# A change to a kernel

A Trainium2 kernel in Tile. Each change is traced through the code before it is run; then its result is given, and at the end why.

## The inputs

From the reference program:

~~~python
kernel_name = 'mk_conv_seq_d2_conv_nchw256_7e3a4a'
~~~

The reference program's inputs, by name, type and shape:

~~~text
x: float32 [2, 256, 64, 64]
L0_conv_mask: float32 [2, 1, 32, 32]
L0_conv_Wq: float32 [256, 256]
L0_conv_bq: float32 [256]
L0_conv_Wk: float32 [256, 256]
L0_conv_bk: float32 [256]
L0_conv_Wv: float32 [256, 256]
L0_conv_bv: float32 [256]
L0_conv_Wf: float32 [256, 512]
L0_conv_bf: float32 [256]
L1_conv_qkv_w: float32 [256, 768]
L1_conv_qkv_b: float32 [768]
L1_conv_out_w: float32 [256, 256]
L1_conv_out_b: float32 [256]
L1_conv_ca_w1: float32 [256, 64]
L1_conv_ca_b1: float32 [64]
L1_conv_ca_w2: float32 [64, 256]
L1_conv_ca_b2: float32 [256]
L1_conv_sa_w1: float32 [64, 4, 7, 7]
L1_conv_sa_b1: float32 [64]
L1_conv_bn1_g: float32 [64]
L1_conv_bn1_b: float32 [64]
L1_conv_bn1_m: float32 [64]
L1_conv_bn1_v: float32 [64]
L1_conv_sa_w2: float32 [256, 1, 7, 7]
L1_conv_sa_b2: float32 [256]
L1_conv_bn2_g: float32 [256]
L1_conv_bn2_b: float32 [256]
L1_conv_bn2_m: float32 [256]
L1_conv_bn2_v: float32 [256]
~~~

## The kernel

This version passes the check below. Parts that the changes do not touch are left out, as marked.

~~~python
import math
from collections import deque
from contextlib import ExitStack
import concourse.bass as bass
import concourse.tile as tile
from concourse import mybir
from concourse.masks import make_identity
from concourse._compat import with_exitstack
F32 = mybir.dt.float32
I32 = mybir.dt.int32
AF = mybir.ActivationFunctionType
ALU = mybir.AluOpType
AX = mybir.AxisListType
PSUM = bass.MemoryType.PSUM
B, C, H, W = 2, 256, 64, 64
N = H * W
P = 128
KC = C // P
CH = 512
NCHUNK = N // CH
HEADS0, HD0 = 8, 32
NPAIR = HEADS0 // 2
HG = 4
NMB = N // P
PB = 4
NPIECE = NMB // PB
AHEAD = 2
EB = 8
DN = 8
EARLY = 9
HEADS1, HD1 = 4, 64
WS = 8
NW = W // WS
CR = 64
KS, PAD = 7, 3
WP = W + 2 * PAD
RB = 30
BLOCKS = ((0, 0, 24), (17, 24, 40), (34, 40, 64))
HALVES = (slice(0, 64), slice(64, 128))
NG = C // 4
UG = 4
UQ = UG // 4
NU = NG // UG
UW = UG * KS
EPS = 1e-5
ROOM = 4 * len(BLOCKS) * UG * WP
SCALE0 = 1.0 / math.sqrt(HD0)
SAFE = 60.0
@with_exitstack
def conv_seq_kernel(ctx: ExitStack, tc: tile.TileContext, a, out):
    nc = tc.nc
    const = ctx.enter_context(tc.tile_pool(name="const", bufs=1))
    dram = ctx.enter_context(tc.tile_pool(name="dram", bufs=1, space=bass.MemoryType.DRAM))
    psum = ctx.enter_context(ExitStack())
    ps = {}
    def psum_layout(name, pairs, ones):
        psum.close()
        for k, n in (("pair", pairs), ("one", ones)):
            ps[k] = psum.enter_context(
                tc.tile_pool(name=f"ps{name}{k}", bufs=n, space=PSUM)
            )
    def psum2(name):
        return ps["pair"].tile([P, 2, CH], F32, tag="s", name=name)
    def psum1(name):
        return ps["one"].tile([P, CH], F32, tag="h", name=name)
    psum_layout("0", 3, 2)
    ident = const.tile([P, P], F32, name="ident")
    make_identity(nc, ident)
    ones = const.tile([P, P], F32, name="ones")
    nc.gpsimd.memset(ones, 1.0)
    headsum = const.tile([P, 32], F32, name="headsum")
# ... lines 72 to 74 left out
    keysum = const.tile([P, HEADS0, 4, HEADS0], F32, name="keysum")
# ... lines 76 to 78 left out
    foldsum = const.tile([P, 3, 4, HEADS0], F32, name="foldsum")
# ... lines 80 to 85 left out
    xo = const.tile([P, KC, WS, WP], F32, name="xo")
    nc.gpsimd.memset(xo, 0.0)
    cbias1 = const.tile([P, NU], F32, name="cbias1")
    q_s = {
        (b, c): dram.tile([P, KC * CH], F32, name=f"qs_{b}_{c}")
# ... lines 91 to 93 left out
    inv_s = {
        (b, c): dram.tile([HG, KC, 4, P], F32, name=f"invs_{b}_{c}")
# ... lines 96 to 98 left out
    mask_s = dram.tile([B, NCHUNK, CH], F32, name="masks")
    x_s = dram.tile([B, len(BLOCKS), P, NG, WP], F32, name="xs")
    w_s = dram.tile([NU, P, 2 * 32 * UW], F32, name="ws")
    k_s, v_s = (
        {
            (b, g, p): dram.tile([P, PB * P], F32, name=f"{n}s_{b}_{g}_{p}")
# ... lines 105 to 111 left out
    def weight(name, shape, src):
        t = const.tile(shape, F32, name=name)
        pending.append((t, src))
        return t
    wf = weight("WfT", [P, 2 * KC, C], a["WfT"].rearrange("(k p) o -> p k o", p=P))
# ... lines 117 to 124 left out
    cb1 = const.tile([P, 1], F32, name="ca_b1")
    cw2 = const.tile([P, C], F32, name="ca_w2")
    for h in range(2):
        pending.append((cb1[64 * h : 64 * h + 64], a["ca_b1"]))
        pending.append((cw2[64 * h : 64 * h + 64], a["ca_w2"]))
    zero_s = dram.tile([P, 2 * 32 * UW], F32, name="zeros")
    r1_s = dram.tile([32 + 4, NU, UW], F32, name="r1s")
    r2_s = dram.tile([32 + 4, NU, 4, UW // 4], F32, name="r2s")
    def prepare(mk, cwp):
        h2 = H // 2
        m3s, mhs = [], []
        for b in range(B):
            m3 = mk.tile([h2, 3, h2 + 2], F32, tag="m3", name=f"m3_{b}")
# ... lines 138 to 144 left out
            nc.gpsimd.dma_start(m3[h2 - 1 : h2, 2, 1 : h2 + 1], a["mask"][b][h2 - 1 : h2, :])
            m3s.append(m3)
        rows = 32 + 4
        bn1 = cwp.tile([rows, NG, 5], F32, name="bn1")
# ... lines 149 to 151 left out
        raw1 = cwp.tile([rows, NG, KS], F32, name="raw1")
        src = a["sa_w1"].rearrange("(h g) k (y x) -> h k y g x", h=2, y=KS)
        for q in range(4):
            nc.gpsimd.dma_start(raw1[KS * q : KS * q + KS], src[q % 2, q // 2])
        yield
        bj = cwp.tile([P, NU, 5], F32, name="bj")
        src = a["bn1"].rearrange("(u j) s o -> j u (s o)", j=4)
        for j in range(4):
            nc.gpsimd.dma_start(bj[32 * j : 32 * j + 32], src[j].partition_broadcast(32))
        bn2 = cwp.tile([rows, 2, 16, 10], F32, name="bn2")
        nc.gpsimd.memset(bn2, 1.0)
        src = a["bn2"].rearrange("(h q j) s k -> h j q (s k)", h=2, j=4)
        for j in range(4):
            for h in range(2):
                nc.gpsimd.dma_start(
                    bn2[KS * j : KS * j + KS, h], src[h, j].partition_broadcast(KS)
                )
                nc.gpsimd.dma_start(bn2[32 + j : 33 + j, h], src[h : h + 1, j])
        yield
        raw2 = cwp.tile([rows, 16, 4, KS], F32, name="raw2")
        src = a["sa_w2"].rearrange("(h q j) k (y x) -> h k j y q x", h=2, j=4, y=KS)
        for i in range(4):
            for j in range(4):
                nc.gpsimd.dma_start(
                    raw2[KS * j : KS * j + KS, :, i, :], src[i % 2, i // 2, j]
                )
        m1 = cwp.tile([rows, NG, KS], F32, name="m1")
        nc.gpsimd.memset(m1, 0.0)
        m2 = cwp.tile([rows, NU, 4, UQ, KS], F32, name="m2")
        nc.gpsimd.memset(m2, 0.0)
        zero = cwp.tile([P, 2 * 32 * UW], F32, name="zero")
# ... lines 183 to 191 left out
        for b, m3 in enumerate(m3s):
            nc.vector.tensor_copy(m3[:, :, 0:1], m3[:, :, 1:2])
            nc.vector.tensor_copy(m3[:, :, h2 + 1 : h2 + 2], m3[:, :, h2 : h2 + 1])
            mid = mk.tile([h2, h2 + 2], F32, tag="mid", name=f"mid_{b}")
            nc.vector.tensor_scalar_mul(mid, m3[:, 1], 0.75)
            mv = mk.tile([h2, 2, h2 + 2], F32, tag="mv", name=f"mv_{b}")
            mh = mk.tile([h2, 2, h2, 2], F32, tag="mh", name=f"mh_{b}")
# ... lines 199 to 202 left out
            m75 = mk.tile([h2, 2, h2], F32, tag="m75", name=f"m75_{b}")
# ... lines 204 to 229 left out
        ):
            g, beta, mean, var, cbias = (t[:, :, i] for i in range(5))
            sc, sh = (cwp.tile(list(g.shape), F32, name=name + i) for i in ("_sc", "_sh"))
            nc.vector.tensor_scalar_add(sc, var, EPS)
            norms.append((g, beta, mean, cbias, sc, sh))
        for n in norms:
            nc.scalar.activation(n[4], n[4], AF.Sqrt)
# ... lines 237 to 257 left out
        for i in range(4):
            h, k = i % 2, i // 2
            v = sc2.rearrange("p (h q) k -> p h q k", h=2)[:, h, :, k]
            nc.vector.tensor_mul(
                m2[0:nd, :, i],
                raw2[0:nd, :, i, :].rearrange("p (u q) x -> p u q x", q=UQ),
                v[0:nd].rearrange("p (u q) -> p u q", q=UQ).unsqueeze(3).to_broadcast(
                    [nd, NU, UQ, KS]
                ),
            )
# ... lines 268 to 278 left out
    def spread(row, n):
        f = row.shape[-1]
        return row.rearrange("p u f -> u p f").to_broadcast([NU, n, f])
    def bands():
        band1 = w_s.rearrange("u p (m f) -> u (p m) f", f=UW)
        band2 = w_s.rearrange("u p (m f) -> u (p m) f", f=UW // 4)
        for u in range(NU):
            nc.sync.dma_start(w_s[u], zero_s)
            yield
# ... lines 288 to 310 left out
    nm = const.tile([P, B * NCHUNK // 4], F32, name="nm")
    flag = const.tile([1, 1], I32, name="flag")
    warm = const.tile([1, 1], F32, name="warm")
    with (
        tc.tile_pool(name="mk", bufs=2) as mk,
        tc.tile_pool(name="w0", bufs=1) as w0,
        tc.tile_pool(name="st0", bufs=2) as st0,
        tc.tile_pool(name="x0", bufs=1) as x0,
        tc.tile_pool(name="cw", bufs=1) as cwp,
        tc.manual_schedule(),
    ):
        idle = w0.tile([P, CH], F32, name="idle")
# ... lines 323 to 327 left out
        for n in ("WqT", "WkT", "WvT"):
            t = w0.tile([P, KC, C], F32, name=n)
            src = a[n].rearrange("(k p) o -> p k o", p=P)
            for kc in range(KC if n == "WqT" else 1):
                ks = slice(kc, kc + 1) if n == "WqT" else slice(0, KC)
                nc.scalar.dma_start(t[:, ks], src[:, ks])
            wqk.append(t)
        wq, wk, wv = wqk
        bias = {}
        for n in ("bq", "bk"):
            t = w0.tile([P, KC], F32, name=n)
            src = a[n].rearrange("h d (g k) -> k (h d) g", g=KC)
            for k in range(2):
                nc.scalar.dma_start(t[64 * k : 64 * k + 64, :], src[k])
            bias[n] = t
        chunks = [(b, c) for b in range(B) for c in range(NCHUNK)]
        xs0 = []
        def load_chunk():
            if len(xs0) == len(chunks):
                return
            b, c = chunks[len(xs0)]
            x = x0.tile([P, KC, CH], F32, name=f"x0_{b}_{c}")
            src = a["x"][b].rearrange("(k p) h w -> p k (h w)", p=P)
            for kc in range(1 if xs0 else KC):
                ks = slice(0, KC) if xs0 else slice(kc, kc + 1)
                nc.sync.dma_start(x[:, ks], src[:, ks, c * CH : (c + 1) * CH])
            xs0.append(x)
        def norms(i, tops):
            s = psum1(f"nrm_{i}")
            for n in range(2 * KC):
                s_ = s[32 * n : 32 * n + 32, 0 : CH // 4]
                nc.tensor.matmul(
                    s_, headsum, tops[:, n].rearrange("p c n -> p (c n)"), start=True, stop=True
                )
            nc.vector.tensor_reduce(nm[:, i : i + 1], s[:, 0 : CH // 4], AX.X, ALU.max)
        prepared = prepare(mk, cwp)
        next(prepared)
        for _ in range(3):
            load_chunk()
        last = None
        for i, (b, c) in enumerate(chunks):
            load_chunk()
            x = xs0[i]
            sq = st0.tile([P, 2 * KC, CH], F32, tag="sq", name=f"sq_{b}_{c}")
            if i % 4 == 0:
                tops = st0.tile([P, 2 * KC, 4, CH // 16], F32, tag="top16", name=f"top16_{i}")
            for n, w in (("q", wq), ("k", wk)):
# ... lines 375 to 389 left out
                t = st0.tile([P, KC, CH], F32, tag=n, name=f"{n}st_{b}_{c}", bufs=3)
# ... lines 391 to 403 left out
            )
            if i > 4 and i % 4 == 2:
                norms(i // 4 - 1, last)
            if i % 4 == 3:
                last = tops
            for t, src in pending[4 * i : 4 * i + 4]:
                nc.scalar.dma_start(t, src)
            if i % 2 == 0:
                next(prepared, None)
        row = psum1("toprow")
        top = w0.tile([P, 1], F32, name="top")
        for i, (b, c) in enumerate(chunks):
# ... lines 416 to 429 left out
            for copy, ms in evict:
                v = st0.tile([P, KC, 4, P], F32, tag="v", name=f"vst_{b}_{c}_{ms.start}", bufs=3)
# ... lines 432 to 443 left out
            elif i == 4:
                nc.tensor.matmul(row[0:1, 0:P], top, ident, start=True, stop=True)
                qk2 = w0.tile([1, 2], F32, name="qk2")
# ... lines 447 to 449 left out
                prod = w0.tile([1, 1], F32, name="prod")
                nc.vector.tensor_mul(prod, qk2[:, 0:1], qk2[:, 1:2])
                nc.vector.tensor_scalar(flag, prod, (SAFE / SCALE0) ** 2, None, ALU.is_le)
            elif i == 6:
                s = psum1("bvf")
                for oc in range(KC):
# ... lines 456 to 463 left out
                nc.vector.tensor_add(bf, s[:, 0:KC], bf)
            next(prepared, None)
            if i == len(chunks) - 4:
                for _ in prepared:
                    pass
                nc.scalar.activation(warm, ones[0:1, 0:1], AF.Exp)
    psum.close()
    def by_columns(out, weights, x, start, stop):
        for o in range(0, weights.shape[-1], 32):
            nc.tensor.matmul(
                out[o : o + 32], weights[:, o : o + 32], x, start=start, stop=stop
            )
    def pipeline(arm, shifted, pools):
        fp, xpool, gp, wp, avp, ctx_conv = pools
        cpool = ctx_conv.enter_context(tc.tile_pool(name=f"conv{arm}", bufs=1))
        ep = ctx_conv.enter_context(tc.tile_pool(name=f"e{arm}", bufs=EB))
        att = ExitStack()
        kvp = att.enter_context(tc.tile_pool(name=f"kv{arm}", bufs=AHEAD + 1))
        qp = att.enter_context(tc.tile_pool(name=f"q{arm}", bufs=2))
        psum_layout(f"att{arm}", 2, 3)
        slots = [
            (b, c, g, m)
            for b in range(B)
            for c in range(NCHUNK)
            for g in range(KC)
            for m in range(NMB)
# ... lines 490 to 492 left out
        now = [0]
        later = deque()
        stages = deque()
        def at(delay, action):
            later.append((now[0] + delay, action))
        def load_piece(n):
            if n * PB >= len(slots):
                return
            b, c, g, m = slots[n * PB]
            p = m // PB
            nm_ = f"{arm}_{b}_{c}_{g}_{p}"
            k = kvp.tile([P, PB * P], F32, tag="k", name=f"k{nm_}")
            nc.sync.dma_start(k, k_s[b, g, p])
            v = kvp.tile([P, PB, P], F32, tag="v", name=f"v{nm_}")
            nc.sync.dma_start(v, v_s[b, g, p].rearrange("p (m d) -> p m d", m=PB))
            kts[b, c, g, p], vts[b, c, g, p] = k, v
        def load_q(b, c):
            q = qp.tile([P, KC, CH], F32, tag="q", name=f"q{arm}_{b}_{c}")
            nc.sync.dma_start(q, q_s[b, c].rearrange("p (g n) -> p g n", g=KC))
            qts[b, c] = q
        def load_x(b, c):
            x = xpool.tile([P, KC, CH], F32, tag="x", name=f"x{arm}_{b}_{c}")
            src = a["x"][b].rearrange("(k p) h w -> p k (h w)", p=P)
            nc.sync.dma_start(x, src[:, :, c * CH : (c + 1) * CH])
            xts[b, c] = x
            mc = gp.tile([P, CH], F32, tag="mc", name=f"mc{arm}_{b}_{c}")
            nc.sync.dma_start(mc, mask_s[b, c].partition_broadcast(P))
            mts[b, c] = mc
        def row_max(b, c, g):
            q = qts[b, c]
            mx = gp.tile([P, 4, HG, NCHUNK], F32, tag="mx", name=f"mx{arm}_{b}_{c}_{g}")
            for p in range(NPIECE):
                k = kvp.tile([P, PB * P], F32, tag="k", name=f"kx{arm}_{b}_{c}_{g}_{p}")
# ... lines 526 to 542 left out
            neg = gp.tile([P, 4, HG], F32, tag="neg", name=f"neg{arm}_{b}_{c}_{g}")
            nc.vector.tensor_reduce(neg, mx, AX.X, ALU.max, negate=True)
            rows = gp.tile([P, CH], F32, tag="rows", name=f"rows{arm}_{b}_{c}_{g}")
# ... lines 546 to 557 left out
            return rows
        shift = [None]
        def scores(i):
            b, c, g, m = slots[i]
            if shifted and m == 0:
                shift[0] = row_max(b, c, g)
            k, q = kts[b, c, g, m // PB], qts[b, c]
# ... lines 565 to 582 left out
            e = es[i] = ep.tile([P, HG, CH], F32, tag="e", name=f"e{arm}_{i}")
            def exp(tile, h):
                nc.scalar.activation(e[:, h, :], tile, AF.Exp, scale=SCALE0)
# ... lines 586 to 588 left out
        def fold(total, b, c, g):
            if g == 0:
                t = cpool.tile([P, 2 * 32 * UW], F32, tag="w0", name=f"fold{arm}_{b}_{c}")
# ... lines 592 to 602 left out
        def products(i):
            b, c, g, m = slots[i]
            chains = 1 if (b, c) == (B - 1, NCHUNK - 1) else 2
            folded = (b, c) < (B - 1, NCHUNK - 2)
            if m == 0:
                acc[0] = avp.tile([P, CH], F32, tag="av", name=f"av{arm}_{i}")
                acc[1] = ep.tile([P, HG, CH], F32, tag="sum", name=f"sum{arm}_{i}", bufs=3)
                totals[b, c, g] = acc[1]
                if chains == 2:
                    room = cpool.tile([P, ROOM], F32, tag="room", name=f"odd{arm}_{i}")
# ... lines 613 to 622 left out
            else:
                total = acc[1 + m % chains]
                nc.vector.tensor_add(total, first.pop(m % chains, total), e)
            if stop and chains == 2:
                nc.vector.tensor_add(acc[1], acc[1], acc[2])
            if stop:
                if g == 0:
                    fts[b, c] = fp.tile([P, KC, CH], F32, tag="f", name=f"f{arm}_{b}_{c}")
                f = fts[b, c]
                nc.scalar.copy(f[:, g, :], av)
                if folded:
                    fold(totals.pop((b, c, g)), b, c, g)
                if g == 0:
                    return
                both = [] if folded else [totals.pop((b, c, gg)) for gg in range(KC)]
                parts = folds.pop((b, c), [])
                inv = fp.tile([P, P], F32, tag="inv", name=f"inv{arm}_{i}")
                rd = fp.tile([P, KC, 4, P], F32, tag="rd", name=f"rd{arm}_{i}")
                def denominators():
                    s = psum2(f"dn{arm}_{i}")
                    terms = [
                        (keysum[:, h].rearrange("p i h -> p (i h)"), both[h // HG][:, h % HG, :])
                        for h in range(HEADS0 if both else 0)
                    ]
                    terms += [(foldsum[:, n], part) for n, part in enumerate(parts)]
                    for n, (weights, x) in enumerate(terms):
                        for q in range(4):
                            r = slice(32 * q, 32 * q + 32)
                            nc.tensor.matmul(
                                s[r, 0, 0:P],
                                weights,
                                x[:, q * P : (q + 1) * P],
                                start=(n == 0),
                                stop=(n == len(terms) - 1),
                            )
                    nc.scalar.copy(inv, s[:, 0, 0:P])
                def store_inv(engines):
                    for q in range(4):
                        engines[q % len(engines)].dma_start(
                            inv_s[b, c][:, :, q].rearrange("h g n -> g h n"),
                            inv[32 * q : 32 * q + HEADS0],
                        )
                def spread(engines):
                    for h in range(HG):
                        engines[h % len(engines)].dma_start(
                            rd[32 * h : 32 * h + 32].rearrange("p g q n -> p (g q n)"),
                            inv_s[b, c][h].rearrange("g q n -> (g q n)").partition_broadcast(32),
                        )
                late = EB + 1 if (b, c) == (0, 0) else 0
                wait = DN + 2 * folded
                at(wait, denominators)
                at(wait + 1, lambda: nc.vector.reciprocal(inv, inv))
                queues = (nc.gpsimd,)
                if (b, c) == (B - 1, NCHUNK - 1):
                    queues = (nc.sync, nc.gpsimd)
                at(wait + 1, lambda: store_inv(queues))
                at(wait + 1, lambda: spread(queues))
                at(wait + 7 + late, lambda: nc.vector.tensor_mul(f, f, rd.rearrange("p g q n -> p g (q n)")))
        def stage(b, c):
            x, f = xts.pop((b, c)), fts.pop((b, c))
            tag = f"{arm}_{b}_{c}"
            mc = mts.pop((b, c))
            s = psum2(f"hy{tag}")
            t = gp.tile([P, KC, CH], F32, tag="t", name=f"t{tag}")
            x1 = gp.tile([P, KC, CH], F32, tag="x1", name=f"x1{tag}")
            xw = [x[:, kc, :].rearrange("p (r w c) -> p w r c", r=WS, w=NW) for kc in range(KC)]
            for half in range(2):
                for oc in range(KC):
                    for kc in range(KC * half, KC * half + KC):
                        by_columns(
                            s[:, oc, :],
                            wf[:, kc, oc * P : (oc + 1) * P],
                            f[:, kc - KC, :] if half else xw[kc],
                            start=(kc == 0),
                            stop=(kc == 2 * KC - 1),
                        )
            for oc in range(KC):
                nc.scalar.activation(
                    t[:, oc, :], s[:, oc, :], AF.Identity, bias=bf[:, oc : oc + 1]
                )
            for oc in range(KC):
# ... lines 704 to 726 left out
            gt = gp.tile([P, half], F32, tag="g", name=f"g{tag}")
# ... lines 728 to 740 left out
            t = gp.tile([P, KC, CH], F32, tag="t", name=f"sg{tag}")
# ... lines 742 to 749 left out
            u = wp.tile([P, KC, CH], F32, tag="u", name=f"u{tag}")
# ... lines 751 to 769 left out
            def project_out(hc, s):
                qk = wp.tile([P, 2, CH], F32, tag=f"qk{hc}", name=f"qk{tag}_{hc}")
                for j in range(2):
                    n = KC * j + hc
                    nc.scalar.activation(
                        qk[:, j, :],
                        s[:, j, :],
                        AF.Identity,
                        bias=bqkv[:, n : n + 1],
                        scale=0.5 * HD1**-0.5 if j == 0 else 0.5,
                    )
                qks.append(qk)
            project_out(0, project(0))
            yield True
# ... lines 784 to 790 left out
                            r = slice(64 * h, 64 * h + 64)
                            p = 64 * ((w + t) % 2)
                            tok = slice(t * P + 64 * w, t * P + 64 * w + 64)
                            at0 = 64 * (4 * hc + t)
                            nc.tensor.matmul(
                                s[p : p + 64, h, at0 : at0 + 64],
                                qk[r, 0, tok],
                                qk[r, 1, tok],
                                start=True,
                                stop=True,
                            )
            e = wp.tile([P, 16, 64], F32, tag="ew", name=f"ew{tag}")
            nc.scalar.copy(e.rearrange("p (h n) k -> p h (n k)", h=2), s)
            mx = gp.tile([P, 16], F32, tag="mxw", name=f"mxw{tag}")
            nc.vector.tensor_reduce(mx, e, AX.X, ALU.max)
            nc.vector.tensor_sub(e, e, mx.unsqueeze(2).to_broadcast([P, 16, 64]))
            yield True
            v = wp.tile([P, 4, C], F32, tag="vw", name=f"vw{tag}")
            s = psum2(f"vw{tag}")
            sv = s.rearrange("p a (t o) -> p (a t) o", t=2)
            for t in range(4):
                for kc in range(KC):
                    by_columns(
                        sv[:, t, :],
                        u[:, kc, t * P : (t + 1) * P],
                        wqkv[:, kc, 2 * C : 3 * C],
                        start=(kc == 0),
                        stop=(kc == KC - 1),
                    )
            nc.scalar.activation(e, e, AF.Exp)
            nc.scalar.copy(v, sv)
            rs = gp.tile([P, 16], F32, tag="rsw", name=f"rsw{tag}")
            nc.vector.tensor_reduce(rs, e, AX.X, ALU.add)
            nc.vector.reciprocal(rs, rs)
            nc.vector.tensor_mul(e, e, rs.unsqueeze(2).to_broadcast([P, 16, 64]))
            yield True
            s = psum2(f"pt{tag}")
            st = s.rearrange("p a (t c h q) -> p a t c h q", t=2, c=KC, h=2)
            for hc in range(KC):
                for h in range(2):
                    for tt in range(2):
                        for odd in range(2):
                            for w in range(2):
                                r = slice(64 * w, 64 * w + 64)
                                p = 64 * ((w + odd) % 2)
                                nc.tensor.matmul(
                                    st[r, odd, tt, hc, h, :],
                                    e[p : p + 64, 8 * h + 4 * hc + 2 * tt + odd, :],
                                    ident[p : p + 64, p : p + 64],
                                    start=True,
                                    stop=True,
                                )
            pt = wp.tile([P, 2, 2, KC, 2, 64], F32, tag="pt", name=f"pt{tag}")
            nc.scalar.copy(pt, st)
            yield True
            s = psum2(f"o{tag}")
            o = s.rearrange("p w (a t q) -> p w a t q", a=KC, t=4)
            for hc in range(2):
                for t in range(4):
                    for w in range(2):
                        for h in range(2):
                            n = 2 * hc + h
                            r = slice(64 * w, 64 * w + 64)
# ... lines 854 to 860 left out
            ots = wp.tile([P, KC, CH], F32, tag="ew", name=f"ot{tag}")
# ... lines 862 to 870 left out
            y = gp.tile([P, KC, CH], F32, tag="t", name=f"y{tag}")
# ... lines 872 to 875 left out
                        wo[:, kc, oc * P : (oc + 1) * P],
                        ots[:, kc],
                        start=(kc == 0),
                        stop=(kc == KC - 1),
                    )
            for oc in range(KC):
                nc.scalar.activation(y[:, oc, :], s[:, oc, :], AF.Identity, bias=bo[:, oc : oc + 1])
            yield
            for oc in range(KC):
                nc.vector.tensor_add(
                    xo[:, oc, :, PAD : PAD + W].rearrange("p r (w c) -> p w r c", c=WS),
                    y[:, oc, :].rearrange("p (w r c) -> p w r c", w=NW, r=WS),
                    u[:, oc, :].rearrange("p (w r c) -> p w r c", w=NW, r=WS),
                )
            last = (b, c) == (B - 1, NCHUNK - 1)
            parts = [(UG * 2, UG * 5), (UG * 5, NG), (0, UG * 2)] if last else [(0, NG)]
            for g0, g1 in parts:
                for oc in range(KC):
                    for n, (x0, _, _) in enumerate(BLOCKS):
                        r0, r1 = max(WS * c, x0 - 1), min(WS * c + WS, x0 + 31)
                        if r0 >= r1:
                            continue
                        for h in range(2):
                            q = 2 * oc + h
                            p = 32 * q + 1 - x0
                            eng = nc.sync if h == 1 and last else nc.gpsimd
                            eng.dma_start(
                                x_s[b, n, p + r0 : p + r1, g0:g1].rearrange("r g w -> g r w"),
                                xo[64 * h + g0 : 64 * h + g1, oc, r0 - WS * c : r1 - WS * c, :],
                            )
                if last and g0 == UG * 2:
                    staged[0](EARLY + 2)
        items = [(u, (0,)) for u in range(EARLY)] + [(u, (1,)) for u in range(2, EARLY)]
        items += [(u, (0, 1)) for u in range(EARLY, NU - 1)]
        items += [(NU - 1, (0,)), (NU - 1, (1,)), (1, (1,)), (0, (1,))]
        staged, held = [], deque()
        def convolve():
            nb = len(BLOCKS)
            early, xcs, ycs = [], [], []
            room = cpool.tile([P, ROOM], F32, tag="room", name=f"xe{arm}")
            room = room.rearrange("p (k n g w) -> p k n g w", k=4, n=nb, g=UG)
            for k in range(4):
                early.append(room[:, k])
            for k in range(2):
                t = cpool.tile([P, B * nb, WP], F32, name=f"yc{arm}{k}")
                nc.gpsimd.memset(t, 0.0)
                ycs.append(t)
            xs, ws, ys = {}, {}, {}
            weights = deque([*range(1, NU), 1])
            dst = out.rearrange("b (g i) r w -> b i r g w", i=4)
            def load_w(u):
                if u >= NU:
                    return
                n = 2 * 32 * UW
                if u == 0:
                    t = cpool.tile([P, n], F32, tag="w0", name=f"w{arm}{u}")
                else:
                    t = ep.tile([P, HG, CH], F32, tag="e", name=f"w{arm}{u}")
                    t = t.rearrange("p h n -> p (h n)")[:, 0:n]
                nc.sync.dma_start(t, w_s[u])
                ws[u] = t
            def load_x(k, queue=None):
                u, images = items[k]
                x = xs[k] = early[k % 4] if k < EARLY else xcs[(k - EARLY) % len(xcs)]
                for i, b in enumerate(images):
                    to = x[:, nb * i : nb * i + nb].rearrange("p n g w -> p n (g w)")
                    src = x_s[b, :, :, UG * u : UG * u + UG, :].rearrange("n p g w -> p n (g w)")
                    if queue is None:
                        nc.sync.dma_start(to, src)
                    else:
                        queue.extend((to[:, n], src[:, n]) for n in range(nb))
            def load_rows(k, queue=None):
                while len(xs) < min(k + 1, len(items)) and (
                    xcs or B - 1 not in items[len(xs)][1]
                ):
                    load_x(len(xs), queue)
            halves = {}
            def differences(k):
                if k >= len(items) or k in halves or len(items[k][1]) == 1 or k not in xs:
                    return
                n = B * nb * UG * WP
                dx = ep.tile([P, HG, CH], F32, tag="e", name=f"dx{arm}{k}")
                dx = dx.rearrange("p h n -> p (h n)")[:, 0:n]
                x = xs[k].rearrange("p n g w -> p (n g w)")
                nc.vector.tensor_sub(dx[:, 0 : n - 1], x[:, 0 : n - 1], x[:, 1:n])
                both = wp.tile([P, 2, CH], F32, tag="qk0", name=f"both{arm}{k}")
                both = both.rearrange("p n k -> p (n k)")[:, 0 : 32 * UG * 3]
                both = both.rearrange("p (m t) -> p m t", t=3)
                w = ws[items[k][0]][:, 0 : 32 * UW].rearrange("p (m d) -> p m d", d=KS)
                nc.vector.tensor_add(both, w[:, :, 0 : KS - 1 : 2], w[:, :, 1:KS:2])
                dx = dx.rearrange("p (n g w) -> p n g w", n=B * nb, g=UG)
                halves[k] = dx, both.rearrange("p (m g) t -> p g t m", g=UG)
            def conv1_pairs(k):
                u, images = items[k]
                differences(k)
                dx, both = halves.pop(k)
                n, c = B * nb, B * nb * W // 2
                w = ws[u][:, 0 : 32 * UW].rearrange("p (m g d) -> p g d m", g=UG, d=KS)
                s = psum1(f"c1{arm}{k}")
                last = avp.tile([P, CH], F32, tag="av", name=f"c1o{arm}{k}")
                even, mid, odd = s[:, 0:c], s[:, c : 2 * c], last[:, 0:c]
                terms = []
                for t in range(4):
                    pair = both[:, :, t] if t < 3 else w[:, :, KS - 1]
                    terms.append((mid, pair, xs[k], 2 * t + 1, t == 0, t == 3))
                for t in range(4):
                    terms.append((even, w[:, :, 2 * t], dx, 2 * t, t == 0, t == 3))
                for t in range(3):
                    terms.append((odd, w[:, :, 2 * t + 1], dx, 2 * t + 1, t == 0, t == 2))
                for out_, weights_, x, d, start, stop in terms:
                    for j in range(4):
# ... lines 987 to 993 left out
                t = wp.tile([P, 2, CH], F32, tag="qk1", name=f"yt{arm}{k}")
                t = t.rearrange("p n k -> p (n k)")[:, 0 : n * W]
                t = t.rearrange("p (m x) -> p m x", x=2)
                both = gp.tile([P, CH // 2], F32, tag="g", name=f"ym{arm}{k}")[:, 0:c]
# ... lines 998 to 1008 left out
            def conv1(k):
                if k >= len(items):
                    return
                u, images = items[k]
                if len(images) > 1:
                    return conv1_pairs(k)
                n = nb * len(images)
                w = ws[u][:, 0 : 32 * UW].rearrange("p (m g d) -> p g d m", g=UG, d=KS)
                if k % 2:
                    s = avp.tile([P, CH], F32, tag="av", name=f"c1{arm}{k}")
                else:
                    s = psum1(f"c1{arm}{k}")
                for d in range(KS):
                    for j in range(4):
                        nc.tensor.matmul(
                            s[32 * j : 32 * j + 32, 0 : n * W],
                            w[:, j, d, :],
                            xs[k][:, 0:n, j, d : d + W],
                            start=(d == 0),
                            stop=(d == KS - 1),
# ... lines 1029 to 1037 left out
            def blocks_of(k, t):
                if k < len(items) - 2:
                    return [t]
                return [t[:, :, n] for n in range(nb)]
            def conv2(k):
                u, images = items[k]
                n = nb * len(images)
                y = ys.pop(k)
                w = ws[u][:, 32 * UW :].rearrange("p (m d) -> p d m", d=KS)
# ... lines 1047 to 1059 left out
                for m in range(len(images)):
                    z = pool.tile([P, 4, nb * W], F32, tag="z", name=f"z{arm}{k}_{m}", bufs=4)
# ... lines 1062 to 1069 left out
                    for part in blocks_of(k, z):
                        nc.scalar.activation(part, part, AF.Copy, bias=0.25, scale=0.25)
                    zs.append(z)
                while held:
                    held.popleft()()
                return zs
            def gate(k, zs):
                u, images = items[k]
                for m in range(len(images)):
                    x = xs[k][:, nb * m : nb * m + nb, :, PAD : PAD + W]
                    x = x.rearrange("p n g x -> p g n x")
                    for z_, x_ in zip(blocks_of(k, zs[m]), blocks_of(k, x)):
                        nc.vector.tensor_mul(z_, z_, x_)
            def store(k, zs, queue):
                u, images = items[k]
                engines = (nc.gpsimd, nc.gpsimd, nc.sync)
                if k == len(items) - 1:
                    engines = (nc.scalar, nc.sync)
                elif k == len(items) - 2:
                    engines = (nc.sync, nc.scalar, nc.sync, nc.gpsimd)
                elif k >= len(items) - 4 or len(images) == 2:
                    engines = (nc.gpsimd, nc.sync)
                each = -(-3 * len(queue) // (nb * 4))
                stores = 0
                for m, b in enumerate(images):
                    for n, (x0, r0, r1) in enumerate(BLOCKS):
                        for i in range(4):
                            p = 32 * i + 1 - x0
                            stores += 1
                            args = (
                                dst[b, i, r0:r1, UG * u : UG * u + UG, :],
                                zs[m][p + r0 : p + r1, :, n, :],
                            )
                            eng = engines[stores % len(engines)]
                            for _ in range(each if eng is nc.sync else 0):
                                if queue:
                                    nc.sync.dma_start(*queue.popleft())
                            if eng is nc.scalar:
                                held.append(lambda a=args: nc.scalar.dma_start(*a))
                            else:
                                eng.dma_start(*args)
                while queue:
                    nc.sync.dma_start(*queue.popleft())
                if k == len(items) - 1:
                    while held:
                        held.popleft()()
            def last_rows(k):
                if not xcs:
                    for n in range(3):
                        t = ep.tile([P, HG, CH], F32, tag="sum", name=f"xl{arm}{n}", bufs=3)
                        t = t.rearrange("p h n -> p (h n)")[:, 0 : B * nb * UG * WP]
                        xcs.append(t.rearrange("p (n g w) -> p n g w", n=B * nb, g=UG, w=WP))
                    xcs.append(pool.tile([P, B * nb, UG, WP], F32, name=f"xl{arm}3"))
                    for n in (2, 0):
                        xcs.append(room[:, n : n + 2].rearrange("p k n g w -> p (k n) g w"))
                load_rows(k)
            staged.append(last_rows)
            load_rows(3)
            load_w(0)
            pool = yield
            for _ in range(6):
                load_w(weights.popleft())
            conv1(0)
            yield
            for k, (u, images) in enumerate(items):
                while len(xs) <= k + 1 < len(items):
                    if not xcs:
                        yield
                    else:
                        load_rows(len(xs))
                conv1(k + 1)
                yield
                z = conv2(k)
                yield
                gate(k, z)
                if k == 0:
                    first = z
                    continue
                queue = deque()
                if xcs:
                    load_rows(k + 4, queue if len(images) == 1 else None)
                elif k + 4 < EARLY:
                    load_rows(k + 4, queue)
                if k == 1:
                    store(0, first, deque())
                store(k, z, queue)
                if weights and (weights[0] <= 1 + EB or k >= EARLY + 5):
                    load_w(weights.popleft())
        def run_later():
            for _ in range(len(later)):
                due, action = later.popleft()
                if due <= now[0]:
                    action()
                else:
                    later.append((due, action))
        def run_stages():
            while stages:
                waits = next(stages[0], stages)
                if waits is not stages:
                    return waits
                stages.popleft()
        banded = bands()
        load_q(0, 0)
        for n in range(AHEAD):
            load_piece(n)
        load_x(0, 0)
        for i in range(2):
            scores(i)()
        for i, (b, c, g, m) in enumerate(slots):
            now[0] = i
            if (b, c, g, m) == (B - 1, NCHUNK - 1, 0, 12):
                for _ in banded:
                    pass
                conv = convolve()
                next(conv)
            if m % PB == 0:
                load_piece(i // PB + AHEAD)
            if g == KC - 1 and m == 0:
                nxt = (b, c + 1) if c + 1 < NCHUNK else (b + 1, 0)
                if nxt[0] < B:
                    load_q(*nxt)
            rest = scores(i + 2) if i + 2 < len(slots) else None
            products(i)
            if rest:
                rest()
            if g == KC - 1 and m == NMB - 1:
                late = 5 if (b, c) < (B - 1, NCHUNK - 2) else 0
                if (b, c) == (0, 0):
                    late = EB + 5
                elif (b, c) == (B - 1, NCHUNK - 2):
                    late = 4
                at(DN + 8 + late, lambda b=b, c=c: stages.append(stage(b, c)))
            run_later()
            if i % 5 == 1:
                next(banded, None)
            if i % 4 == 0:
                run_stages()
# ... lines 1207 to 1209 left out
        conv.send(att.enter_context(tc.tile_pool(name=f"late{arm}", bufs=1)))
        next(conv)
        while later:
            now[0] += 1
            run_later()
            if len(slots) + DN <= now[0] <= len(slots) + DN + 2:
                next(conv)
        while stages:
# ... lines 1218 to 1223 left out
    def arm(name, shifted):
        with (
            tc.tile_pool(name=f"f{name}", bufs=1) as fp,
            tc.tile_pool(name=f"x{name}", bufs=1) as xpool,
            tc.tile_pool(name=f"g{name}", bufs=1) as gp,
            tc.tile_pool(name=f"w{name}", bufs=1) as wp,
            tc.tile_pool(name=f"av{name}", bufs=1, space=PSUM) as avp,
            ExitStack() as ctx_conv,
            tc.manual_schedule(),
        ):
            pipeline(name, shifted, (fp, xpool, gp, wp, avp, ctx_conv))
    safe = nc.values_load(flag[0:1, 0:1], min_val=0, max_val=1)
    with tc.If(safe > 0) as cond:
# ... lines 1237 to 1239 left out
def _layout(inputs):
    import numpy as np
    t = {k: np.asarray(v) for k, v in inputs.items()}
    l0 = {k[len("L0_conv_") :]: v for k, v in t.items() if k.startswith("L0_conv_")}
    l1 = {k[len("L1_conv_") :]: v for k, v in t.items() if k.startswith("L1_conv_")}
    def cols(v):
        return v.reshape(-1, P).T
    def pairs(v):
        return v.reshape(NPAIR, 2, HD0).transpose(1, 2, 0)
    def shuffled(v):
        v = v.reshape((CR, 2, 2) + v.shape[1:])
        return np.moveaxis(v, (2, 0, 1), (0, 1, 2)).reshape((P, 2) + v.shape[3:])
    bn1 = np.stack([l1[n] for n in ("bn1_g", "bn1_b", "bn1_m", "bn1_v", "sa_b1")], 1)
    bn2 = np.stack([shuffled(l1[n]) for n in ("bn2_g", "bn2_b", "bn2_m", "bn2_v", "sa_b2")], 1)
    arrays = {
# ... lines 1255 to 1268 left out
        "ca_w1": l1["ca_w1"],
        "ca_b1": l1["ca_b1"][:, None],
        "ca_w2": l1["ca_w2"],
        "ca_b2": cols(l1["ca_b2"]),
        "sa_w1": shuffled(l1["sa_w1"].reshape(C, KS * KS)),
        "sa_w2": shuffled(l1["sa_w2"].reshape(C, KS * KS)),
        "bn1": bn1[:, :, None],
        "bn2": bn2,
    }
    return {k: np.ascontiguousarray(v) for k, v in arrays.items()}
def kernel(**inputs):
    import concourse.bacc as bacc
# ... lines 1281 to 1283 left out
    aps = {
        k: nc.dram_tensor(f"in_{k}_dram", v.shape, mybir.dt.from_np(v.dtype), kind="ExternalInput").ap()
        for k, v in arrays.items()
    }
    out = nc.dram_tensor("out_0_dram", (B, C, H, W), F32, kind="ExternalOutput").ap()
    with tile.TileContext(nc) as tc:
        conv_seq_kernel(tc, aps, out)
    r = run_bass_kernel_spmd(nc, [{f"in_{k}_dram": v for k, v in arrays.items()}], core_ids=[0])
    return r.results[0]["out_0_dram"]
~~~

## The check

Each version is built for the chip and then run in the instruction-level simulator with its race detector on. The run must end, and the outputs must be finite and agree with the reference within bounds. A version can fail by a data race, a semaphore race, a deadlock, NaN or inf, wrong values, a read of memory that it has not written, or a refusal by the build. The simulator fills memory that was never written with NaN and refuses most reads of bytes that still belong to an earlier tile. Tile gives a tile its slot at its first write; tiles of one tag take their slots in the order in which the code first writes them, while other ready work may be reordered; a deadlock over slots is found when the kernel is built.

## Change 1, to the kernel above

~~~diff
--- before.py
+++ after.py
@@ -669,7 +669,7 @@
                             inv_s[b, c][h].rearrange("g q n -> (g q n)").partition_broadcast(32),
                         )
                 late = EB + 1 if (b, c) == (0, 0) else 0
-                wait = DN + 2 * folded
+                wait = DN + 3 * folded
                 at(wait, denominators)
                 at(wait + 1, lambda: nc.vector.reciprocal(inv, inv))
                 queues = (nc.gpsimd,)
@@ -819,7 +819,7 @@
                     )
             nc.scalar.activation(e, e, AF.Exp)
             nc.scalar.copy(v, sv)
-            rs = gp.tile([P, 16], F32, tag="rsw", name=f"rsw{tag}")
+            rs = gp.tile([P, 16], F32, tag="mxw", name=f"rsw{tag}")
             nc.vector.tensor_reduce(rs, e, AX.X, ALU.add)
             nc.vector.reciprocal(rs, rs)
             nc.vector.tensor_mul(e, e, rs.unsqueeze(2).to_broadcast([P, 16, 64]))
@@ -904,10 +904,12 @@
                                 xo[64 * h + g0 : 64 * h + g1, oc, r0 - WS * c : r1 - WS * c, :],
                             )
                 if last and g0 == UG * 2:
-                    staged[0](EARLY + 2)
-        items = [(u, (0,)) for u in range(EARLY)] + [(u, (1,)) for u in range(2, EARLY)]
+                    staged[0](FIRST + 2)
+        items = [(u, (0,)) for u in (*range(EARLY), NU - 1)]
+        items += [(u, (1,)) for u in range(2, EARLY)]
         items += [(u, (0, 1)) for u in range(EARLY, NU - 1)]
-        items += [(NU - 1, (0,)), (NU - 1, (1,)), (1, (1,)), (0, (1,))]
+        items += [(NU - 1, (1,)), (1, (1,)), (0, (1,))]
+        FIRST = EARLY + 1
         staged, held = [], deque()
         def convolve():
             nb = len(BLOCKS)
@@ -921,7 +923,7 @@
                 nc.gpsimd.memset(t, 0.0)
                 ycs.append(t)
             xs, ws, ys = {}, {}, {}
-            weights = deque([*range(1, NU), 1])
+            weights = deque([*range(1, EARLY), NU - 1, *range(EARLY, NU - 1), 1])
             dst = out.rearrange("b (g i) r w -> b i r g w", i=4)
             def load_w(u):
                 if u >= NU:
@@ -929,6 +931,8 @@
                 n = 2 * 32 * UW
                 if u == 0:
                     t = cpool.tile([P, n], F32, tag="w0", name=f"w{arm}{u}")
+                elif u == NU - 1:
+                    t = pool.tile([P, n], F32, name=f"w{arm}{u}")
                 else:
                     t = ep.tile([P, HG, CH], F32, tag="e", name=f"w{arm}{u}")
                     t = t.rearrange("p h n -> p (h n)")[:, 0:n]
@@ -936,12 +940,14 @@
                 ws[u] = t
             def load_x(k, queue=None):
                 u, images = items[k]
-                x = xs[k] = early[k % 4] if k < EARLY else xcs[(k - EARLY) % len(xcs)]
+                x = xs[k] = early[k % 4] if k < FIRST else xcs[(k - FIRST) % len(xcs)]
                 for i, b in enumerate(images):
                     to = x[:, nb * i : nb * i + nb].rearrange("p n g w -> p n (g w)")
                     src = x_s[b, :, :, UG * u : UG * u + UG, :].rearrange("n p g w -> p n (g w)")
                     if queue is None:
                         nc.sync.dma_start(to, src)
+                    elif len(images) == 2:
+                        queue.append((to, src))
                     else:
                         queue.extend((to[:, n], src[:, n]) for n in range(nb))
             def load_rows(k, queue=None):
@@ -1147,13 +1153,13 @@
                     continue
                 queue = deque()
                 if xcs:
-                    load_rows(k + 4, queue if len(images) == 1 else None)
-                elif k + 4 < EARLY:
+                    load_rows(k + 4 + (k >= EARLY + 2), queue if len(images) == 1 else None)
+                elif k + 4 < FIRST:
                     load_rows(k + 4, queue)
                 if k == 1:
                     store(0, first, deque())
                 store(k, z, queue)
-                if weights and (weights[0] <= 1 + EB or k >= EARLY + 5):
+                if weights and (k <= 4 or k >= EARLY + 5):
                     load_w(weights.popleft())
         def run_later():
             for _ in range(len(later)):
~~~

### Trace

1. The hunks in order.
- `wait`: DN + 3*folded; moves `denominators`, `reciprocal`, `store_inv`, `spread` and the `f` multiply one tick later.
- `rs` takes tag "mxw" in `gp` (bufs=1), shared with `mx`.
- `staged[0](FIRST + 2)`, new `items`, `FIRST = 10`.
- `weights` reordered; `w15` moves from `ep` tag "e" to the `late` pool.
- `load_x`: `early` for k < 10, else `xcs[(k - 10) % len(xcs)]`; a new queue branch for pairs.
- Main loop: deeper look-ahead from k >= 11; new `load_w` condition.

2. Does the `f` multiply still precede `stage`? The multiply is at wait + 7 + late, the stage at DN + 8 + late'. Middle folded chunk: 18 against 21. Chunk (0,0): 11+7+9 = 27 against 8+8+13 = 29. Chunk (1,6), not folded: 15 against 20. The multiply stays first in each case.

3. Tag "mxw": `mx` is last read by `tensor_sub(e, e, mx...)`, traced before `tensor_reduce(rs, e, ...)`. Both are [P,16]. The next chunk's `mx` follows `tensor_mul(e, e, rs...)`. One slot is enough.

4. Items. NU = 64/4 = 16, EARLY = 9.
- k 0..8: (u=k, image 0); k 9: (15, image 0).
- k 10..16: (u 2..8, image 1).
- k 17..22: (u 9..14, both images).
- k 23: (15,1); k 24: (1,1); k 25: (0,1).
26 items, as before; each unit covers both images once.

5. Is each weight traced before its first use? The deque is 1..8, 15, 9..14, 1. Six loads give 1..6. `continue` skips k=0. k=1 loads 7, k=2 loads 8, k=3 loads 15, k=4 loads 9. Then k=14..18 load 10..14, and k=19 reloads 1. `conv1(k + 1)` runs in trip k: the first `conv1` with w15 is at trip 8, with w9 at trip 16, with w10 at 17, with w14 at 21, with the reloaded w1 at 23. All are loaded earlier. `pool` is bound by `pool = yield` before trip 3. `FIRST` is a closure variable set before any `stage` runs.

6. Slots of tag "e" (EB = 8). After trip 4 the live weights are w2..w9, eight tiles; w1 ends with `conv2(1)`, and w9 takes its slot. The old condition `weights[0] <= 1 + EB` gave the same set. w2 ends at item 10, w3 at 11, up to w8 at 16. At w10 (trip 14), w2..w6 are done. The `dx` tiles start with item 17. w15 lives outside the tag, so it can last to item 23. No slot cycle in the printed lines.

7. Space. w15 is 2*32*28*4 = 7168 bytes per partition more in `late`. The total cannot be formed from the printed lines; that pool opens late, at `conv.send`.

8. `early` ring, four views of `room`. Item k+4 is loaded after `gate(k)` while k+4 < 10, so trip 5 loads item 9 into `early[1]`, after `gate(5)`, the last reader of item 5. Does item 9 read staged data? `x_s[0, :, :, 60:64]` was written by the image-0 stages. The guard `B - 1 not in items[..][1]` holds for item 9.

9. How far does the loop get before `xcs` exists? `while len(xs) <= k + 1` yields. After trip 5 len(xs) = 10. Trips up to 8 run fully; trip 9 waits at the top for item 10, with `conv1(9)` traced but `conv2(9)` and `gate(9)` not. The old code waited at trip 8 with item 8 in `early[0]`. The drivers of `conv` in lines 1218-1223 are left out.

10. `last_rows(12)` loads items 10, 11, 12 into xcs[0..2], the three "sum" tiles. They read groups 8..19, written by the first part `(UG*2, UG*5)` = (8, 20). That matches. With `xcs` set, `load_rows` first loads any missing items below 10, as before.

11. `xcs` has six entries: three "sum" tiles, `xl3`, xcs[4] = `room[:, 2:4]`, xcs[5] = `room[:, 0:2]`. The mapping is item 13→3, 14→4, 15→5, 16→0, 17→1, 18→2, 19→3, 20→4, 21→5, 22→0, 23→1, 24→2, 25→3. Does a load overwrite rows that a later-traced op still reads? Tile orders by trace, so the load must be traced after the last `gate`.
- Trip 9, after `gate(9)`: `load_rows(13)`, xcs[3], fresh.
- Trip 10: item 14 into xcs[4]; a single image writes n 0:3 = room k=2, last item 6. Done.
- Trip 11: k >= 11 gives k+5 = 16, so items 15 and 16. Item 15 writes room k=0, last item 8, done. Item 16 goes to xcs[0], held by item 10, gated in trip 10.
- Trip 12: item 17 into xcs[1], item 11, done. In general trip k loads k+5 over item k-1, already gated.
- Trip 15: item 20 fills room 2:4 over item 14 and item 7. Trip 16: item 21 fills room 0:2 over item 15 and item 9.
- Trip 20: item 25 over item 19. Later trips stop at `len(items)`.

12. If `xcs` is filled while the loop is still earlier, say trip 6: `load_rows(10)` does nothing with len(xs) = 13; trip 8 asks for 12, nothing; trip 9 loads 13. The same sequence follows.

13. Is the source staged before the read? Item 13 (u=5, groups 20..23, image 1) needs part (20, 64). `staged[0]` is called inside the final section of `stage`, with no `yield` before the remaining parts, so all parts are traced before `conv` resumes. Items 24 and 25 read part (0, 8), also traced.

14. The queue. With pairs, `queue.append((to, src))` is now reached from trips 12..16, which are single-image. `to` is [p, 3, 280] and `src` is `n p g w -> p n (g w)`, the form of the direct `dma_start`. `store` ends with `while queue: nc.sync.dma_start(...)`, so all of trip k's loads are traced within trip k. Trip 11 queues 6 entries: `each` = ceil(18/12) = 2, drained. From trip 17 the queue is None and loads go direct. At k=1, `store(0, first, deque())` is separate. `differences` needs `k in xs`; `conv1_pairs(17)` runs at trip 16 with xs[17] loaded at trip 12. Its other call sites are left out; earlier loads can only make `dx` appear sooner, at a call for k+2 at trip 15, when w9 is loaded and "e" slots are free.

15. PSUM parity in `conv1`: `k % 2` picks `avp` or `psum1`. Item 16 (even, `psum1`) precedes pair 17, which takes one of each. Item 23 (odd, `avp`) follows pair 22, whose `last` is evacuated inside `conv1_pairs`. Tile serialises the single `av` slot; the evacuation lines are left out. `blocks_of` and the `store` engine choices depend on `len(items)`, unchanged at 26; stored regions remain disjoint per (b, u).

16. Weighing. No printed line yields a fault. The riskiest new access is the k+5 load into the six-entry `xcs` ring; it is closed by `gate(k, z)` standing before `load_rows`, with the overwritten item being k-1. Residual risks, in order: SBUF space for the 7168-byte w15, then a slot cycle through the unprinted drivers or tag "w0". The forecast is a pass.

Verdict before the run: it passes the check (chance of passing: 77 in 100).

### Result

The version passed the check. It also gave the right result on a Trainium2 chip.

## Why change 1 passed

A near version deadlocked:

~~~text
DeadlockException: Deadlock detected!
Tile wa10_29033 (needed by I-29034, InstDMACopy from kernel.py::939) is waiting for a slot of tag 'e' of pool 'ea' (bufs=8); all of that tag's slots are held by wa2_28041, wa3_28043, wa4_28045, wa5_28047, wa6_28049, wa7_28382, wa8_28514, wa9_28852.
If the tiles on a line above must be live at the same time, raise bufs= for their tag or give some of them another tag.
  line 1295, in kernel: with tile.TileContext(nc) as tc:
~~~

From that version to this one:

~~~diff
--- before.py
+++ after.py
@@ -1160,5 +1160,5 @@
                     store(0, first, deque())
                 store(k, z, queue)
-                if weights and (k < EARLY or k >= EARLY + 5):
+                if weights and (k <= 4 or k >= EARLY + 5):
                     load_w(weights.popleft())
         def run_later():
~~~

The tightest place is tag "e" (`bufs=EB`, 8 slots). The deque is 1..8, 15, 9..14, 1. Six loads take w1..w6, and `k <= 4` lets trips 1 to 4 load w7, w8, w15 and w9. w15 goes to `pool`, and w1 ends with `conv2(1)`, so w2..w9 fill exactly eight slots. w2 stays live until item 10, `(2, (1,))`. `k >= EARLY + 5` holds w10 back to trip 14, when items 10..14 have released w2..w6.

The near version has `k < EARLY`, so trip 5 loads w10 as a ninth live tile. The message says this: `wa10_29033` waits for a slot of 'e', held by `wa2` to `wa9`. The message does not name the rest of the cycle; likely the rows of item 10, whose end frees w2, are loaded by a later `nc.sync.dma_start` behind the blocked one under `tc.manual_schedule()`.

The rule comes from the message and the code: no more than `bufs` tiles of one tag may be live together. That deadlock was found at build, so no program reached a chip. The old condition `weights[0] <= 1 + EB` also stopped at w9. This version passed in the simulator and, separately, gave the right result on a chip.

The trace in hindsight. Step 6 decided it: w2..w9 are eight tiles, and w10 waits for trip 14. A false statement, in step 14: "From trip 17 the queue is None". That holds for trips 17 to 22; trips 23 to 25 are single-image and pass the queue, which stays empty because trip 20 loaded item 25.

Steps 9, 14 and 15 rested on left-out lines; step 14's "call for k+2 at trip 15" was a guess. The result settles both doubts of step 16: the 7168 bytes of w15 fit, and no slot cycle arose. Step 16 ranked the `xcs` ring riskiest; the near version broke on tag "e".

To carry over. When a change reorders a prefetch list or rewrites the condition that pops it, run the trips by hand and count the live tiles of the tag against `bufs` at each load, including tiles that a later item reads again.
